# Longer token tail, reworked schedule of the last MLP blocks, deferred output rows, and DMA zero padding of the tables

A Trainium2 kernel in Tile, reviewed for correctness before it was run.

## The reference

~~~python
import numpy as np
import jax
import jax.numpy as jnp
def _softmax(x, axis=-1):
    return jax.nn.softmax(x, axis=axis)
def _gelu(x):
    return jax.nn.gelu(x, approximate=True)
def _silu(x):
    return jax.nn.silu(x)
def _sigmoid(x):
    return jax.nn.sigmoid(x)
def _layernorm(x, axis=-1, eps=1e-5):
    m = jnp.mean(x, axis=axis, keepdims=True)
    v = jnp.var(x, axis=axis, keepdims=True)
    return (x - m) / jnp.sqrt(v + eps)
def _scatter_add(tgt, idx, src, axis=0):
    return tgt.at[idx].add(src)
def _segment_sum(src, seg, n):
    return jax.ops.segment_sum(src, seg, n)
kernel_name = 'mk_rec_standalone_d1_rec_73007f'
def setup_inputs(seed: int = 0):
    np.random.seed(seed)
    _w = jnp.asarray
    def _rec_inputs():
        import jax
        import jax.numpy as jnp
        _rk = jax.random.key(seed)
        r_token_idx = jnp.stack([jax.random.randint(jax.random.fold_in(jax.random.fold_in(_rk, 1), 0), (16384,), 2, 50000, jnp.int32), jax.random.randint(jax.random.fold_in(jax.random.fold_in(_rk, 1), 1), (16384,), 10, 49996, jnp.int32), jax.random.randint(jax.random.fold_in(jax.random.fold_in(_rk, 1), 2), (16384,), 0, 49995, jnp.int32), jax.random.randint(jax.random.fold_in(jax.random.fold_in(_rk, 1), 3), (16384,), 2, 49991, jnp.int32), jax.random.randint(jax.random.fold_in(jax.random.fold_in(_rk, 1), 4), (16384,), 0, 49990, jnp.int32), jax.random.randint(jax.random.fold_in(jax.random.fold_in(_rk, 1), 5), (16384,), 6, 49999, jnp.int32), jax.random.randint(jax.random.fold_in(jax.random.fold_in(_rk, 1), 6), (16384,), 4, 50000, jnp.int32), jax.random.randint(jax.random.fold_in(jax.random.fold_in(_rk, 1), 7), (16384,), 1, 49993, jnp.int32), jax.random.randint(jax.random.fold_in(jax.random.fold_in(_rk, 1), 8), (16384,), 2, 49982, jnp.int32), jax.random.randint(jax.random.fold_in(jax.random.fold_in(_rk, 1), 9), (16384,), 0, 49993, jnp.int32), jax.random.randint(jax.random.fold_in(jax.random.fold_in(_rk, 1), 10), (16384,), 1, 49998, jnp.int32), jax.random.randint(jax.random.fold_in(jax.random.fold_in(_rk, 1), 11), (16384,), 4, 49998, jnp.int32), jax.random.randint(jax.random.fold_in(jax.random.fold_in(_rk, 1), 12), (16384,), 2, 49994, jnp.int32), jax.random.randint(jax.random.fold_in(jax.random.fold_in(_rk, 1), 13), (16384,), 7, 49996, jnp.int32), jax.random.randint(jax.random.fold_in(jax.random.fold_in(_rk, 1), 14), (16384,), 10, 49995, jnp.int32), jax.random.randint(jax.random.fold_in(jax.random.fold_in(_rk, 1), 15), (16384,), 1, 49995, jnp.int32), jax.random.randint(jax.random.fold_in(jax.random.fold_in(_rk, 1), 16), (16384,), 12, 49997, jnp.int32), jax.random.randint(jax.random.fold_in(jax.random.fold_in(_rk, 1), 17), (16384,), 19, 49995, jnp.int32), jax.random.randint(jax.random.fold_in(jax.random.fold_in(_rk, 1), 18), (16384,), 13, 49997, jnp.int32), jax.random.randint(jax.random.fold_in(jax.random.fold_in(_rk, 1), 19), (16384,), 5, 49991, jnp.int32), jax.random.randint(jax.random.fold_in(jax.random.fold_in(_rk, 1), 20), (16384,), 8, 49997, jnp.int32), jax.random.randint(jax.random.fold_in(jax.random.fold_in(_rk, 1), 21), (16384,), 8, 49997, jnp.int32), jax.random.randint(jax.random.fold_in(jax.random.fold_in(_rk, 1), 22), (16384,), 6, 49982, jnp.int32), jax.random.randint(jax.random.fold_in(jax.random.fold_in(_rk, 1), 23), (16384,), 2, 49999, jnp.int32), jax.random.randint(jax.random.fold_in(jax.random.fold_in(_rk, 1), 24), (16384,), 3, 49998, jnp.int32), jax.random.randint(jax.random.fold_in(jax.random.fold_in(_rk, 1), 25), (16384,), 4, 49991, jnp.int32), jax.random.randint(jax.random.fold_in(jax.random.fold_in(_rk, 1), 26), (16384,), 5, 50000, jnp.int32), jax.random.randint(jax.random.fold_in(jax.random.fold_in(_rk, 1), 27), (16384,), 3, 50000, jnp.int32), jax.random.randint(jax.random.fold_in(jax.random.fold_in(_rk, 1), 28), (16384,), 12, 49995, jnp.int32), jax.random.randint(jax.random.fold_in(jax.random.fold_in(_rk, 1), 29), (16384,), 8, 49989, jnp.int32), jax.random.randint(jax.random.fold_in(jax.random.fold_in(_rk, 1), 30), (16384,), 8, 50000, jnp.int32), jax.random.randint(jax.random.fold_in(jax.random.fold_in(_rk, 1), 31), (16384,), 0, 50000, jnp.int32)], axis=1)
        r_mh1_idx = jax.random.randint(jax.random.fold_in(_rk, 2), (16384, 20), 0, 1000, jnp.int32)
        r_mh2_idx = jnp.stack([jax.random.randint(jax.random.fold_in(jax.random.fold_in(_rk, 3), 0), (16384,), 0, 5000, jnp.int32), jax.random.randint(jax.random.fold_in(jax.random.fold_in(_rk, 3), 1), (16384,), 1, 5000, jnp.int32), jax.random.randint(jax.random.fold_in(jax.random.fold_in(_rk, 3), 2), (16384,), 0, 5000, jnp.int32), jax.random.randint(jax.random.fold_in(jax.random.fold_in(_rk, 3), 3), (16384,), 0, 5000, jnp.int32), jax.random.randint(jax.random.fold_in(jax.random.fold_in(_rk, 3), 4), (16384,), 1, 5000, jnp.int32), jax.random.randint(jax.random.fold_in(jax.random.fold_in(_rk, 3), 5), (16384,), 0, 4999, jnp.int32), jax.random.randint(jax.random.fold_in(jax.random.fold_in(_rk, 3), 6), (16384,), 0, 5000, jnp.int32), jax.random.randint(jax.random.fold_in(jax.random.fold_in(_rk, 3), 7), (16384,), 0, 5000, jnp.int32), jax.random.randint(jax.random.fold_in(jax.random.fold_in(_rk, 3), 8), (16384,), 0, 5000, jnp.int32), jax.random.randint(jax.random.fold_in(jax.random.fold_in(_rk, 3), 9), (16384,), 0, 5000, jnp.int32), jax.random.randint(jax.random.fold_in(jax.random.fold_in(_rk, 3), 10), (16384,), 0, 5000, jnp.int32), jax.random.randint(jax.random.fold_in(jax.random.fold_in(_rk, 3), 11), (16384,), 0, 5000, jnp.int32), jax.random.randint(jax.random.fold_in(jax.random.fold_in(_rk, 3), 12), (16384,), 0, 5000, jnp.int32), jax.random.randint(jax.random.fold_in(jax.random.fold_in(_rk, 3), 13), (16384,), 0, 4999, jnp.int32), jax.random.randint(jax.random.fold_in(jax.random.fold_in(_rk, 3), 14), (16384,), 0, 5000, jnp.int32), jax.random.randint(jax.random.fold_in(jax.random.fold_in(_rk, 3), 15), (16384,), 0, 5000, jnp.int32), jax.random.randint(jax.random.fold_in(jax.random.fold_in(_rk, 3), 16), (16384,), 0, 4999, jnp.int32), jax.random.randint(jax.random.fold_in(jax.random.fold_in(_rk, 3), 17), (16384,), 0, 5000, jnp.int32), jax.random.randint(jax.random.fold_in(jax.random.fold_in(_rk, 3), 18), (16384,), 0, 5000, jnp.int32), jax.random.randint(jax.random.fold_in(jax.random.fold_in(_rk, 3), 19), (16384,), 0, 4998, jnp.int32)], axis=1)
        r_mh3_idx = jnp.stack([jax.random.randint(jax.random.fold_in(jax.random.fold_in(_rk, 4), 0), (16384,), 4, 10000, jnp.int32), jax.random.randint(jax.random.fold_in(jax.random.fold_in(_rk, 4), 1), (16384,), 1, 10000, jnp.int32), jax.random.randint(jax.random.fold_in(jax.random.fold_in(_rk, 4), 2), (16384,), 2, 10000, jnp.int32), jax.random.randint(jax.random.fold_in(jax.random.fold_in(_rk, 4), 3), (16384,), 0, 9998, jnp.int32), jax.random.randint(jax.random.fold_in(jax.random.fold_in(_rk, 4), 4), (16384,), 0, 10000, jnp.int32), jax.random.randint(jax.random.fold_in(jax.random.fold_in(_rk, 4), 5), (16384,), 0, 9998, jnp.int32), jax.random.randint(jax.random.fold_in(jax.random.fold_in(_rk, 4), 6), (16384,), 2, 10000, jnp.int32), jax.random.randint(jax.random.fold_in(jax.random.fold_in(_rk, 4), 7), (16384,), 5, 10000, jnp.int32), jax.random.randint(jax.random.fold_in(jax.random.fold_in(_rk, 4), 8), (16384,), 1, 9999, jnp.int32), jax.random.randint(jax.random.fold_in(jax.random.fold_in(_rk, 4), 9), (16384,), 0, 10000, jnp.int32), jax.random.randint(jax.random.fold_in(jax.random.fold_in(_rk, 4), 10), (16384,), 0, 10000, jnp.int32), jax.random.randint(jax.random.fold_in(jax.random.fold_in(_rk, 4), 11), (16384,), 0, 9995, jnp.int32), jax.random.randint(jax.random.fold_in(jax.random.fold_in(_rk, 4), 12), (16384,), 0, 9998, jnp.int32), jax.random.randint(jax.random.fold_in(jax.random.fold_in(_rk, 4), 13), (16384,), 1, 9999, jnp.int32), jax.random.randint(jax.random.fold_in(jax.random.fold_in(_rk, 4), 14), (16384,), 0, 10000, jnp.int32), jax.random.randint(jax.random.fold_in(jax.random.fold_in(_rk, 4), 15), (16384,), 0, 10000, jnp.int32), jax.random.randint(jax.random.fold_in(jax.random.fold_in(_rk, 4), 16), (16384,), 0, 10000, jnp.int32), jax.random.randint(jax.random.fold_in(jax.random.fold_in(_rk, 4), 17), (16384,), 0, 10000, jnp.int32), jax.random.randint(jax.random.fold_in(jax.random.fold_in(_rk, 4), 18), (16384,), 0, 10000, jnp.int32), jax.random.randint(jax.random.fold_in(jax.random.fold_in(_rk, 4), 19), (16384,), 2, 9999, jnp.int32)], axis=1)
        r_oh1_idx = jax.random.randint(jax.random.fold_in(_rk, 5), (16384,), 0, 100, jnp.int32)
        r_oh2_idx = jax.random.randint(jax.random.fold_in(_rk, 6), (16384,), 0, 50, jnp.int32)
        r_oh3_idx = jax.random.randint(jax.random.fold_in(_rk, 7), (16384,), 0, 20, jnp.int32)
        r_oh4_idx = jax.random.randint(jax.random.fold_in(_rk, 8), (16384,), 0, 1000, jnp.int32)
        return r_token_idx, r_mh1_idx, r_mh2_idx, r_mh3_idx, r_oh1_idx, r_oh2_idx, r_oh3_idx, r_oh4_idx
    r_token_idx, r_mh1_idx, r_mh2_idx, r_mh3_idx, r_oh1_idx, r_oh2_idx, r_oh3_idx, r_oh4_idx = _rec_inputs()
    def _L0_rec_setup():
        import jax, jax.numpy as jnp
        import numpy as np
        B = 8192
        L_TOK, L_MH = (32, 20)
        EMB = 64
        TOK_V, TOK_D = (50000, 300)
        key = jax.random.key(seed)
        ks = iter(jax.random.split(key, 64))
        def ridx(hi, shape):
            return jax.random.randint(next(ks), shape, 0, hi, dtype=jnp.int32)
        def rn(shape, scale=0.02):
            return jax.random.normal(next(ks), shape, dtype=jnp.float32) * scale
        return {'token_idx': ridx(TOK_V, (B, L_TOK)), 'mh1_idx': ridx(1000, (B, L_MH)), 'mh2_idx': ridx(5000, (B, L_MH)), 'mh3_idx': ridx(10000, (B, L_MH)), 'oh1_idx': ridx(100, (B,)), 'oh2_idx': ridx(50, (B,)), 'oh3_idx': ridx(20, (B,)), 'oh4_idx': ridx(1000, (B,)), 'word_emb': rn((TOK_V, TOK_D), 1.0), 'emb_mh1': rn((1000, EMB)), 'emb_mh2': rn((5000, EMB)), 'emb_mh3': rn((10000, EMB)), 'emb_oh1': rn((100, EMB)), 'emb_oh2': rn((50, EMB)), 'emb_oh3': rn((20, EMB)), 'emb_oh4': rn((1000, EMB)), 'wide_mh1': rn((1000, 1)), 'wide_mh2': rn((5000, 1)), 'wide_mh3': rn((10000, 1)), 'wide_oh1': rn((100, 1)), 'wide_oh2': rn((50, 1)), 'wide_oh3': rn((20, 1)), 'wide_oh4': rn((1000, 1)), 'W1': rn((748, 1024)), 'b1': jnp.zeros((1024,), jnp.float32), 'W2': rn((1024, 512)), 'b2': jnp.zeros((512,), jnp.float32), 'W3': rn((512, 256)), 'b3': jnp.zeros((256,), jnp.float32), 'Wd': rn((256, 1)), 'bd': jnp.zeros((1,), jnp.float32)}
    _L0_rec_all = _L0_rec_setup()
    _L0_rec_in = {k: v for k, v in _L0_rec_all.items() if k in ('word_emb', 'emb_mh1', 'emb_mh2', 'emb_mh3', 'emb_oh1', 'emb_oh2', 'emb_oh3', 'emb_oh4', 'wide_mh1', 'wide_mh2', 'wide_mh3', 'wide_oh1', 'wide_oh2', 'wide_oh3', 'wide_oh4', 'W1', 'b1', 'W2', 'b2', 'W3', 'b3', 'Wd', 'bd', )}
    del _L0_rec_all
    return {
        "r_token_idx": r_token_idx,
        "r_mh1_idx": r_mh1_idx,
        "r_mh2_idx": r_mh2_idx,
        "r_mh3_idx": r_mh3_idx,
        "r_oh1_idx": r_oh1_idx,
        "r_oh2_idx": r_oh2_idx,
        "r_oh3_idx": r_oh3_idx,
        "r_oh4_idx": r_oh4_idx,
        "L0_rec_word_emb": _L0_rec_in["word_emb"],
        "L0_rec_emb_mh1": _L0_rec_in["emb_mh1"],
        "L0_rec_emb_mh2": _L0_rec_in["emb_mh2"],
        "L0_rec_emb_mh3": _L0_rec_in["emb_mh3"],
        "L0_rec_emb_oh1": _L0_rec_in["emb_oh1"],
        "L0_rec_emb_oh2": _L0_rec_in["emb_oh2"],
        "L0_rec_emb_oh3": _L0_rec_in["emb_oh3"],
        "L0_rec_emb_oh4": _L0_rec_in["emb_oh4"],
        "L0_rec_wide_mh1": _L0_rec_in["wide_mh1"],
        "L0_rec_wide_mh2": _L0_rec_in["wide_mh2"],
        "L0_rec_wide_mh3": _L0_rec_in["wide_mh3"],
        "L0_rec_wide_oh1": _L0_rec_in["wide_oh1"],
        "L0_rec_wide_oh2": _L0_rec_in["wide_oh2"],
        "L0_rec_wide_oh3": _L0_rec_in["wide_oh3"],
        "L0_rec_wide_oh4": _L0_rec_in["wide_oh4"],
        "L0_rec_W1": _L0_rec_in["W1"],
        "L0_rec_b1": _L0_rec_in["b1"],
        "L0_rec_W2": _L0_rec_in["W2"],
        "L0_rec_b2": _L0_rec_in["b2"],
        "L0_rec_W3": _L0_rec_in["W3"],
        "L0_rec_b3": _L0_rec_in["b3"],
        "L0_rec_Wd": _L0_rec_in["Wd"],
        "L0_rec_bd": _L0_rec_in["bd"],
    }
def reference(r_token_idx, r_mh1_idx, r_mh2_idx, r_mh3_idx, r_oh1_idx, r_oh2_idx, r_oh3_idx, r_oh4_idx, L0_rec_word_emb, L0_rec_emb_mh1, L0_rec_emb_mh2, L0_rec_emb_mh3, L0_rec_emb_oh1, L0_rec_emb_oh2, L0_rec_emb_oh3, L0_rec_emb_oh4, L0_rec_wide_mh1, L0_rec_wide_mh2, L0_rec_wide_mh3, L0_rec_wide_oh1, L0_rec_wide_oh2, L0_rec_wide_oh3, L0_rec_wide_oh4, L0_rec_W1, L0_rec_b1, L0_rec_W2, L0_rec_b2, L0_rec_W3, L0_rec_b3, L0_rec_Wd, L0_rec_bd):
    import jax
    import jax.numpy as jnp
    def _L0_rec_ref(token_idx, mh1_idx, mh2_idx, mh3_idx, oh1_idx, oh2_idx, oh3_idx, oh4_idx, word_emb, emb_mh1, emb_mh2, emb_mh3, emb_oh1, emb_oh2, emb_oh3, emb_oh4, wide_mh1, wide_mh2, wide_mh3, wide_oh1, wide_oh2, wide_oh3, wide_oh4, W1, b1, W2, b2, W3, b3, Wd, bd):
        import jax, jax.numpy as jnp
        import numpy as np
        B = 8192
        L_TOK, L_MH = (32, 20)
        EMB = 64
        TOK_V, TOK_D = (50000, 300)
        tok = word_emb[token_idx].mean(axis=1)
        e1 = emb_mh1[mh1_idx].mean(axis=1)
        e2 = emb_mh2[mh2_idx].mean(axis=1)
        e3 = emb_mh3[mh3_idx].mean(axis=1)
        o1 = emb_oh1[oh1_idx]
        o2 = emb_oh2[oh2_idx]
        o3 = emb_oh3[oh3_idx]
        o4 = emb_oh4[oh4_idx]
        emb = jnp.concatenate([tok, e1, e2, e3, o1, o2, o3, o4], axis=1)
        wide = (wide_mh1[mh1_idx].sum(axis=(1, 2)) + wide_mh2[mh2_idx].sum(axis=(1, 2)) + wide_mh3[mh3_idx].sum(axis=(1, 2)) + wide_oh1[oh1_idx][:, 0] + wide_oh2[oh2_idx][:, 0] + wide_oh3[oh3_idx][:, 0] + wide_oh4[oh4_idx][:, 0])[:, None]
        h = jax.nn.relu(emb @ W1 + b1)
        h = jax.nn.relu(h @ W2 + b2)
        h = jax.nn.relu(h @ W3 + b3)
        return jax.nn.sigmoid(h @ Wd + bd + wide)
    y = _L0_rec_ref(r_token_idx, r_mh1_idx, r_mh2_idx, r_mh3_idx, r_oh1_idx, r_oh2_idx, r_oh3_idx, r_oh4_idx, L0_rec_word_emb, L0_rec_emb_mh1, L0_rec_emb_mh2, L0_rec_emb_mh3, L0_rec_emb_oh1, L0_rec_emb_oh2, L0_rec_emb_oh3, L0_rec_emb_oh4, L0_rec_wide_mh1, L0_rec_wide_mh2, L0_rec_wide_mh3, L0_rec_wide_oh1, L0_rec_wide_oh2, L0_rec_wide_oh3, L0_rec_wide_oh4, L0_rec_W1, L0_rec_b1, L0_rec_W2, L0_rec_b2, L0_rec_W3, L0_rec_b3, L0_rec_Wd, L0_rec_bd)
    return y
~~~

## The kernel before

This version passed the check below.

~~~python
from contextlib import ExitStack
import concourse.bass as bass
import concourse.tile as tile
from concourse import mybir
from concourse.masks import make_identity
from concourse._compat import with_exitstack
F32 = mybir.dt.float32
BF16 = mybir.dt.bfloat16
FP8 = mybir.dt.float8e3
I32 = mybir.dt.int32
U32 = mybir.dt.uint32
U16 = mybir.dt.uint16
AF = mybir.ActivationFunctionType
ALU = mybir.AluOpType
AX = mybir.AxisListType
P = 128
N_TOK, TOK_D = 32, 300
N_MH, EMB = 20, 64
ROW = EMB + 1
D1, D2, D3 = 1024, 512, 256
TOK_GROUP = 2
TOK_LAG = 3
TOK_BUFS = 7
HOT_BUFS = 3
WAKE = 16
EARLY = 3
BLOCK = 256
LAYER_TILES = 3
LAST_TILES = 2
HALF = P // 2
UPPER = 256.0
COUNT = 64.0
N_SMALL = 3 * N_MH + 4
ONEHOT = 6
SPLIT = 7
PART = 3 * SPLIT
STEPS = -(-HALF // ONEHOT)
TABLE_PACE = 1.5
LAYER_TIME = 2.5
SMALL = ("e1", "o4", "e2", "e3", "o1", "o2", "o3")
WIDE_IN_FRONT = ("mh1", "mh3", "oh2", "oh4")
COLUMN = {f: k * ROW for k, f in enumerate(("e1", "e2", "e3", "o1", "o2", "o3", "o4"))}
TOK_AT = 7 * ROW
WIDE_AT = COLUMN["o4"]
G_COLS = TOK_AT + TOK_D
IDX_MH = N_TOK
IDX_COLS = N_TOK + N_SMALL
@with_exitstack
def tile_rec_kernel(
    ctx: ExitStack,
    tc: tile.TileContext,
    idx: bass.AP,
    word: bass.AP,
    mh1: bass.AP,
    mh2: bass.AP,
    mh3: bass.AP,
    oh1: bass.AP,
    oh2: bass.AP,
    oh3: bass.AP,
    oh4: bass.AP,
    w1: bass.AP,
    b1: bass.AP,
    w2: bass.AP,
    b2: bass.AP,
    w3: bass.AP,
    b3: bass.AP,
    wd: bass.AP,
    bd: bass.AP,
    out: bass.AP,
):
    nc = tc.nc
    B = out.shape[0]
    NSUB, N = BLOCK // P, LAYER_TILES * P
    M1, M2, M3 = D1 // P, D2 // P, D3 // P
    tables = {"e1": mh1, "o4": oh4, "e2": mh2, "e3": mh3, "o1": oh1, "o2": oh2, "o3": oh3}
    slices, n_h = {}, 0
    for f in SMALL:
        n = -(-tables[f].shape[0] // P)
        slices[f] = (n_h, n_h + n)
        n_h += n
    tokp = ctx.enter_context(tc.tile_pool(name="tok", bufs=TOK_BUFS))
    const = ctx.enter_context(tc.tile_pool(name="const", bufs=1))
    idxp = ctx.enter_context(tc.tile_pool(name="idx", bufs=3))
    keyp = ctx.enter_context(tc.tile_pool(name="keys", bufs=1))
    scp = ctx.enter_context(tc.tile_pool(name="sc", bufs=2))
    ohp = ctx.enter_context(tc.tile_pool(name="onehot", bufs=HOT_BUFS))
    cp = ctx.enter_context(tc.tile_pool(name="counts", bufs=2))
    gp = ctx.enter_context(tc.tile_pool(name="g", bufs=2))
    wp = ctx.enter_context(tc.tile_pool(name="wide", bufs=2))
    xp = ctx.enter_context(tc.tile_pool(name="x", bufs=2))
    hp = ctx.enter_context(tc.tile_pool(name="h", bufs=1))
    ps_h = ctx.enter_context(tc.tile_pool(name="ps_h", bufs=2, space=bass.MemoryType.PSUM))
    ps_c = ctx.enter_context(tc.tile_pool(name="ps_c", bufs=2, space=bass.MemoryType.PSUM))
    ps_g = ctx.enter_context(tc.tile_pool(name="ps_g", bufs=1, space=bass.MemoryType.PSUM))
    ps_v = ctx.enter_context(tc.tile_pool(name="ps_v", bufs=1, space=bass.MemoryType.PSUM))
    chunk_rows = [
        [(0, 300, 428)],
        [(0, 428, 556)],
        [(0, 556, 684)],
        [(1, 684, 748), (1 + EMB, 0, TOK_D - 2 * P)],
        [(0, TOK_D - 2 * P, TOK_D - P)],
        [(0, TOK_D - P, TOK_D)],
    ]
    chunk_k = [max(at + b - a for at, a, b in rows) for rows in chunk_rows]
    chunk_at = [1, 1 + 2 * ROW, 1 + 4 * ROW, WIDE_AT, G_COLS - 2 * P, G_COLS - P]
    NK = len(chunk_rows)
    N_EARLY = 3
    ident = const.tile([P, P], F32, name="ident")
    make_identity(nc, ident)
    ident_bf = const.tile([P, P], BF16, name="ident_bf")
    nc.vector.tensor_copy(ident_bf, ident)
    scale = const.tile([P, NK], F32, name="scale")
    nc.vector.memset(scale, 1.0)
    nc.vector.memset(scale[:, 0:1], 1.0 / N_MH)
    nc.vector.memset(scale[0:EMB, 1:2], 1.0 / N_MH)
    nc.vector.memset(scale[:, 4:6], 1.0 / N_TOK)
    nc.vector.tensor_reduce(scale[:, 3:4], ident[:, 0 : 1 + EMB], AX.X, ALU.add)
    nc.vector.tensor_scalar(
        scale[:, 3:4], scale[:, 3:4], 1.0 - 1.0 / N_TOK, 1.0 / N_TOK, op0=ALU.mult, op1=ALU.add
    )
    own = ps_v.tile([P, 512], F32, name="own")
    tok_sum = own[:, 128 : 128 + TOK_D]
    iota_i = keyp.tile([P, n_h], I32, name="iota_i", tag="low")
    nc.gpsimd.iota(iota_i, pattern=[[1, n_h]], base=0, channel_multiplier=0)
    iota_s = keyp.tile([P, n_h], BF16, name="iota_s", tag="keys")
    nc.vector.tensor_copy(iota_s, iota_i)
    nc.vector.tensor_copy(own[:, 0 : n_h // 2], iota_s.bitcast(F32))
    iota = own[:, 0 : n_h // 2].bitcast(BF16)
    first = const.tile([P, 2, N_SMALL], I32, name="first")
    lookups = [("e1", N_MH), ("e2", N_MH), ("e3", N_MH), ("o1", 1), ("o2", 1), ("o3", 1), ("o4", 1)]
    at = 0
    for f, n in lookups:
        nc.vector.memset(first[:, :, at : at + n], slices[f][0])
        at += n
    terms = const.tile([P, n_h, 3 * ROW], BF16, name="terms")
    minus_count = const.tile([P, P], BF16, name="minus_count")
    nc.vector.tensor_single_scalar(minus_count, ident, -1.0 / COUNT, op=ALU.mult)
    def load_tables(part0, tag):
        raw = hp.tile([P, PART, ROW], F32, name="raw", tag=tag)
        for f in SMALL:
            table, (h0, h1) = tables[f], slices[f]
            full, rest = divmod(table.shape[0], P)
            a, b = max(h0, part0), min(h0 + full, part0 + PART)
            if a < b:
                nc.sync.dma_start(
                    out=raw[:, a - part0 : b - part0, :],
                    in_=table[(a - h0) * P : (b - h0) * P, :].rearrange("(h p) d -> p h d", p=P),
                )
            if rest and part0 <= h0 + full < part0 + PART:
                nc.vector.memset(raw[:, h0 + full - part0, :], 0.0)
                nc.sync.dma_start(out=raw[0:rest, h0 + full - part0, :], in_=table[full * P :, :])
        return raw
    def convert_tables():
        tags = ("even", "odd")
        parts = range(0, n_h, PART)
        raws = [load_tables(parts[k], tags[k]) for k in range(2)]
        yield
        pieces = []
        for k, part0 in enumerate(parts):
            for at in range(part0, min(part0 + PART, n_h), SPLIT):
                pieces.append((k, at, min(at + SPLIT, part0 + PART, n_h)))
        def term(p, c):
            _, a, b = pieces[p]
            return terms[:, a:b, c * ROW : (c + 1) * ROW]
        def rows(p):
            k, a, b = pieces[p]
            return raws[k][:, a - parts[k] : b - parts[k], :]
        def make(p, c):
            if c == 0:
                nc.scalar.activation(term(p, 0), rows(p), AF.Copy, scale=COUNT)
                return
            _, a, b = pieces[p]
            left = ps_h.tile([P, SPLIT, ROW], F32, name="left", tag="ph")[:, 0 : b - a, :]
            nc.tensor.matmul(left, ident, rows(p), start=True, stop=False)
            for k in range(c):
                nc.tensor.matmul(left, minus_count, term(p, k), start=False, stop=(k == c - 1))
            nc.scalar.activation(term(p, c), left, AF.Copy, scale=COUNT)
        for step in range(len(pieces) + 2):
            for c in (2, 1, 0):
                if 0 <= step - c < len(pieces):
                    make(step - c, c)
            k, _, b = pieces[min(max(step - 2, 0), len(pieces) - 1)]
            if step >= 2 and b in parts and k + 2 < len(parts):
                raws.append(load_tables(parts[k + 2], tags[k % 2]))
            yield 1
    w1_sb = const.tile([P, NK, D1], F32, name="w1_sb")
    w2_sb = const.tile([P, M1, D2], F32, name="w2_sb")
    w3_sb = const.tile([P, M2, D3], F32, name="w3_sb")
    wd_sb = const.tile([P, M3], F32, name="wd_sb")
    b1_sb = const.tile([P, M1], F32, name="b1_sb")
    b2_sb = const.tile([P, M2], F32, name="b2_sb")
    b3_sb = const.tile([P, M3], F32, name="b3_sb")
    bd_sb = const.tile([1, 1], F32, name="bd_sb")
    def load_weights():
        nc.vector.memset(w1_sb[0:1, 3, :], 0.0)
        for k, rows in enumerate(chunk_rows):
            for at, a, b in rows:
                nc.sync.dma_start(out=w1_sb[at : at + b - a, k, :], in_=w1[a:b, :])
        nc.sync.dma_start(out=w2_sb, in_=w2.rearrange("(k p) m -> p k m", p=P))
        nc.sync.dma_start(out=w3_sb, in_=w3.rearrange("(k p) m -> p k m", p=P))
        for sb, dram in ((wd_sb, wd), (b1_sb, b1), (b2_sb, b2), (b3_sb, b3), (bd_sb, bd)):
            nc.sync.dma_start(out=sb, in_=dram)
    g_of = {}
    def features(t):
        if t not in g_of:
            g_of[t] = gp.tile([P, G_COLS], F32, name="g")
        return g_of[t]
    n_groups = N_TOK // TOK_GROUP
    n_all = B // P * n_groups + TOK_LAG
    summed = set()
    token_indices = {}
    def add_up(t, q, rows):
        a, b = rows[:, 0:TOK_D], rows[:, TOK_D : 2 * TOK_D]
        if q == 0:
            nc.vector.tensor_add(tok_sum, a, b)
        else:
            nc.vector.tensor_add(tok_sum, tok_sum, a)
            to = tok_sum
            if q == n_groups - 1:
                to = features(t)[:, TOK_AT:G_COLS]
                summed.add(t)
            nc.vector.tensor_add(to, tok_sum, b)
    def tokens():
        under_way = []
        for n in range(n_all):
            if n < n_all - TOK_LAG:
                t, q = divmod(n, n_groups)
                it = token_indices[t // NSUB][:, t % NSUB, :].bitcast(U32)
                rows = tokp.tile([P, TOK_GROUP * TOK_D], F32, name="tok_rows")
                for r in range(TOK_GROUP):
                    j = q * TOK_GROUP + r
                    nc.gpsimd.indirect_dma_start(
                        out=rows[:, r * TOK_D : (r + 1) * TOK_D],
                        out_offset=None,
                        in_=word,
                        in_offset=bass.IndirectOffsetOnAxis(ap=it[:, j : j + 1], axis=0),
                    )
                under_way.append((t, q, rows))
            if n >= TOK_LAG:
                add_up(*under_way.pop(0))
            yield 1
    def load_indices(blk):
        b0 = blk * BLOCK
        it = idxp.tile([P, NSUB, N_TOK], I32, name="it")
        nc.sync.dma_start(
            out=it, in_=idx[b0 : b0 + BLOCK, 0:N_TOK].rearrange("(s p) c -> p s c", p=P)
        )
        ix = keyp.tile([P, 2, N_SMALL], I32, name="ix")
        for s in range(NSUB):
            nc.sync.dma_start(
                out=ix[s * HALF : (s + 1) * HALF],
                in_=idx[b0 + s * P : b0 + (s + 1) * P, IDX_MH:IDX_COLS].rearrange(
                    "(p f) c -> p f c", f=2
                ),
            )
        token_indices[blk] = it
        return ix
    def lookup_keys(ix):
        low = keyp.tile([P, 2, N_SMALL], I32, name="low", tag="low")
        nc.vector.tensor_single_scalar(low, ix, P - 1, op=ALU.bitwise_and)
        nc.vector.tensor_single_scalar(ix, ix, 7, op=ALU.logical_shift_right)
        keys = keyp.tile([P, 2, 2 * N_SMALL], BF16, name="keys", tag="keys")
        view = keys.rearrange("p w (f c) -> p w f c", f=2)
        nc.vector.tensor_copy(view[:, 0], low)
        nc.vector.tensor_add(view[:, 1], ix, first)
        return keys
    def key_columns(keys):
        two = ps_c.tile([P, 2, 512], F32, name="pc")
        pk = two[:, 0, 0:P].bitcast(BF16).rearrange("p (w c) -> p w c", w=2)
        for w in range(2):
            nc.tensor.transpose(pk[:, w, :], keys[:, w, :], ident_bf)
        sc = scp.tile([P, P, 2, 2], BF16, name="sc")
        def evict():
            nc.vector.tensor_copy(
                sc.rearrange("p c w d -> p w c d"), pk.unsqueeze(3).to_broadcast([P, 2, P, 2])
            )
        return sc, evict
    def one_hots(sc, s, i):
        b = i * ONEHOT
        rows = min(ONEHOT, HALF - b)
        hot = ohp.tile([P, 2 * ONEHOT, n_h], BF16, name="hot")
        shape = [P, 2 * rows, n_h // 2, 2]
        at = s * HALF + b
        nc.vector.tensor_tensor(
            hot[:, 0 : 2 * rows, :].rearrange("p i (n d) -> p i n d", d=2),
            iota.rearrange("p (n d) -> p n d", d=2).unsqueeze(1).to_broadcast(shape),
            sc[:, at : at + rows].rearrange("p b w d -> p (b w) d").unsqueeze(2).to_broadcast(shape),
            ALU.is_equal,
        )
        upper = hot.rearrange("p (k w) n -> p k w n", w=2)[HALF:P, 0:rows, 0, 0:P]
        nc.scalar.activation(upper, upper, AF.Copy, scale=UPPER)
        return hot
    def counts(cnt, hot, i):
        b = i * ONEHOT
        rows = min(ONEHOT, HALF - b)
        n = rows // 2
        pc = ps_c.tile([P, 2, 512], F32, name="pc")
        for k in range(rows):
            at = k % n * n_h
            nc.tensor.matmul(
                pc[:, k // n, at : at + n_h], hot[:, 2 * k, 0:P], hot[:, 2 * k + 1, :], start=True, stop=True
            )
        nc.scalar.activation(
            cnt[:, :, b : b + rows].rearrange("l h (g k) -> l h g k", g=2),
            pc[:, :, 0 : n * n_h].rearrange("l g (k h) -> l h g k", h=n_h),
            AF.Copy,
        )
    def field_columns(g, pair):
        a, b = COLUMN[pair[0]], COLUMN[pair[-1]]
        by_field = g[:, 0:TOK_AT].rearrange("p (f d) -> p f d", d=ROW)
        return by_field[:, a // ROW : b // ROW + 1 : max((b - a) // ROW, 1)]
    def small_sums(t, cnt):
        by_slice = cnt.bitcast(FP8)
        for i in (0, 2, 4, 6):
            pair = SMALL[i : i + 2]
            n = len(pair)
            pg = ps_g.tile([P, 2, 3 * ROW], F32, name="pg")
            def evict(pair=pair, n=n, pg=pg):
                nc.vector.tensor_reduce(
                    field_columns(features(t), pair),
                    pg[:, 0:n, :].rearrange("p f (c d) -> p f d c", c=3),
                    AX.X,
                    ALU.add,
                )
            for j, f in enumerate(pair):
                h0, h1 = slices[f]
                for h in range(h0, h1):
                    nc.tensor.matmul(
                        pg[:, j, :], by_slice[:, h, :], terms[:, h, :], start=(h == h0), stop=(h == h1 - 1)
                    )
                    yield evict if f == pair[-1] and h == h1 - 1 else None
    def wide_term(g):
        wide = wp.tile([P, 1], F32, name="wide")
        nc.vector.tensor_reduce(
            wide,
            g[:, 2 * ROW - 1 : 8 * ROW - 1].rearrange("p (c d) -> p c d", d=2 * ROW)[:, :, 0:2],
            AX.XY,
            ALU.add,
        )
        nc.vector.tensor_add(g[:, WIDE_AT : WIDE_AT + 1], wide, g[:, 0:1])
    class Block:
        def __init__(self, first, n):
            self.first, self.n, self.missing = first, n * P, NK * n
            self.x = xp.tile([P, NK, N], F32, name="x")
        def transpose(self, t, ks):
            at = (t - self.first) * P
            g = features(t)
            n = 3
            banks = len(ks) // n
            if banks > 1:
                two = ps_c.tile([P, 2, 512], F32, name="pc")
            else:
                two = ps_h.tile([P, 1, n * P], F32, name="pt", tag="ph")
            pt = two[:, :, 0 : n * P].rearrange("p a (c b) -> p a c b", c=n)
            for j, k in enumerate(ks):
                c = chunk_at[k]
                nc.tensor.transpose(pt[:, j // n, j % n, :], g[:, c : c + P], ident)
            self.missing -= len(ks)
            def evict():
                nc.vector.tensor_tensor(
                    self.x[:, ks[0] : ks[-1] + 1, at : at + P].rearrange("p (a c) b -> p a c b", a=banks),
                    pt,
                    scale[:, ks[0] : ks[-1] + 1]
                    .rearrange("p (a c) -> p a c", a=banks)
                    .unsqueeze(3)
                    .to_broadcast([P, banks, n, P]),
                    ALU.mult,
                )
            return evict
        def chunk(self, k):
            return self.x[: chunk_k[k], k, 0 : self.n]
        def wide(self):
            return self.x[0:1, 3, 0 : self.n]
    def early_part(block):
        part = []
        for pair in range(2):
            two = ps_c.tile([P, 2, 512], F32, name="pc")
            for m in range(2):
                part.append(two[:, m, :])
                for k in range(N_EARLY):
                    nc.tensor.matmul(
                        part[-1][:, 0 : block.n],
                        w1_sb[: chunk_k[k], k, (2 * pair + m) * P : (2 * pair + m + 1) * P],
                        block.chunk(k),
                        start=(k == 0),
                        stop=False,
                    )
        return part
    pending = []
    def flush_outputs():
        while pending:
            pending.pop(0)()
    def layer(dst, weights, bias, srcs, n_out, part=None):
        n = srcs[0].shape[-1]
        for m in range(n_out):
            begun = part is not None and m < 4
            ph = part[m] if begun else ps_h.tile([P, N], F32, name="ph", tag="ph")
            for k, src in enumerate(srcs):
                if begun and k < N_EARLY:
                    continue
                if k == len(srcs) - 1:
                    flush_outputs()
                nc.tensor.matmul(
                    ph[:, 0:n],
                    weights[: src.shape[0], k, m * P : (m + 1) * P],
                    src,
                    start=(k == 0),
                    stop=(k == len(srcs) - 1),
                )
                if k < len(srcs) - 1:
                    yield 1
            def evict(m=m, ph=ph):
                nc.scalar.activation(dst[:, m, 0:n], ph[:, 0:n], AF.Relu, bias=bias[:, m : m + 1])
            pending.append(evict)
            yield 1
    def mlp(block, part=None):
        n = block.n
        h1 = hp.tile([P, M1, N], F32, name="h1", tag="odd")
        yield from layer(h1, w1_sb, b1_sb, [block.chunk(k) for k in range(NK)], M1, part)
        h2 = hp.tile([P, M2, N], F32, name="h2", tag="even")
        yield from layer(h2, w2_sb, b2_sb, [h1[:, k, 0:n] for k in range(M1)], M2)
        flush_outputs()
        h3 = hp.tile([P, M3 + 1, N], F32, name="h3", tag="odd")
        yield from layer(h3, w3_sb, b3_sb, [h2[:, k, 0:n] for k in range(M2)], M3)
        po = ps_h.tile([1, N], F32, name="po", tag="ph")
        for k in range(M3):
            if k == M3 - 1:
                flush_outputs()
            nc.tensor.matmul(
                po[:, 0:n], wd_sb[:, k : k + 1], h3[:, k, 0:n], start=(k == 0), stop=(k == M3 - 1)
            )
            yield 1
        y = h3[0:1, M3, 0:n]
        nc.vector.tensor_add(y, po[:, 0:n], block.wide())
        nc.scalar.activation(y, y, AF.Sigmoid, bias=bd_sb)
        b0 = block.first * P
        nc.sync.dma_start(out=out[b0 : b0 + n, :].rearrange("n o -> o n"), in_=y)
    class Paced:
        def __init__(self, gen, size=1):
            self.gen, self.size, self.done = gen, size, 0
        def to(self, size):
            while self.done < size:
                work = next(self.gen, self)
                if work is self:
                    return
                self.done += (work or 0) * self.size
        def finish(self):
            for _ in self.gen:
                pass
    n_of = {f: slices[f][1] - slices[f][0] for f in SMALL}
    sizes_of_pairs = [sum(n_of[f] for f in SMALL[i : i + 2]) for i in (0, 2, 4, 6)]
    large = -(-sizes_of_pairs[1] // 6)
    early_sums = {1: sizes_of_pairs[0], 9: sizes_of_pairs[2], **{i: large for i in range(3, 8)}}
    late_sums = {2: large, 10: sizes_of_pairs[3]}
    sums_done = [0]
    for i in range(STEPS):
        sums_done.append(min(sums_done[-1] + early_sums.get(i, 0) + late_sums.get(i, 0), n_h))
    later = []
    def run_sums(gen, n, step, due):
        for _ in range(n):
            evict = next(gen, None)
            if evict:
                later.append((due, evict))
    def flush(step):
        for entry in [e for e in later if e[0] <= step]:
            later.remove(entry)
            entry[1]()
    tiles = B // P
    n_steps = tiles * STEPS + WAKE
    mlp_work = NK * M1 + M1 * M2 + M2 * M3 + M3
    sizes = [LAYER_TILES] * ((tiles - LAST_TILES) // LAYER_TILES) + [1] * LAST_TILES
    ends = [n for k, size in enumerate(sizes) for n in [sum(sizes[: k + 1])] * size]
    block_of = {}
    def ready(t):
        return max(-(-(n_groups * (t + 1) + TOK_LAG) * n_steps // n_all) + 1, (t + 2) * STEPS + 2)
    def block_for(t):
        if t not in block_of:
            n = ends[t] - t
            block = Block(t, n)
            block_of.update({t + k: block for k in range(n)})
        return block_of[t]
    ctx.enter_context(tc.manual_schedule())
    ix = load_indices(0)
    toks = Paced(tokens())
    tables_on_chip = convert_tables()
    next(tables_on_chip)
    tables_on_chip = Paced(tables_on_chip)
    sc, evict = key_columns(lookup_keys(ix))
    evict()
    hot = one_hots(sc, 0, 0)
    layers, cnt, sums, waiting = None, None, None, []
    for step in range(n_steps):
        t, i = divmod(step, STEPS)
        s = t % NSUB
        blk = t // NSUB + 1
        more = blk * NSUB < tiles
        if i == 0:
            sums = small_sums(t - 1, cnt) if 1 <= t <= tiles else None
            if t < tiles:
                if s == 0 and t:
                    sc = next_sc
                cnt = cp.tile([P, n_h, HALF], U16, name="cnt", tag="counts")
        if t < tiles:
            hot_now = hot
            if more and s == 0 and i == 0:
                ix = load_indices(blk)
            if more and s == 0 and i == 8:
                next_keys = lookup_keys(ix)
            if i < STEPS - 1:
                hot = one_hots(sc, s, i + 1)
            elif t + 1 < tiles:
                hot = one_hots(next_sc if s == NSUB - 1 else sc, (s + 1) % NSUB, 0)
            flush_outputs()
            counts(cnt, hot_now, i)
            tables_on_chip.to(TABLE_PACE * (step - 2))
            if t == 1 and i == STEPS - 1:
                load_weights()
        else:
            flush_outputs()
        if sums:
            run_sums(sums, early_sums.get(i, 0), step, step)
        if waiting and step >= waiting[0][0]:
            _, k, ks = waiting[0]
            if k in summed or ks[0] < N_EARLY and k == tiles - 1:
                waiting.pop(0)
                block = block_for(k)
                later.append((step, block.transpose(k, ks)))
                if not block.missing:
                    flush(step)
                    if layers:
                        layers.finish()
                    layers = Paced(mlp(block), LAYER_TIME * block.n / P)
                    last = block.first + block.n // P
                    begin, left = step, min(ready(ends[last] - 1) if last < tiles else n_steps, n_steps - EARLY) - step
        toks.to(n_all * (step + 1) / n_steps)
        if t < tiles and more and s == 1 and i == 5:
            next_sc, evict = key_columns(next_keys)
            later.append((step, evict))
        ahead = 0
        if sums:
            ahead = n_h * (i + 1) / STEPS - sums_done[i + 1]
        if layers:
            layers.to(mlp_work * layers.size * (step + 1 - begin) / left + ahead)
        if sums:
            run_sums(sums, late_sums.get(i, 0), step, step + 1)
        flush(step)
        if i == 0 and 2 <= t <= tiles + 1:
            wide_term(features(t - 2))
            if t - 2 < tiles - 1:
                waiting.append((step + 2, t - 2, range(NK)))
            else:
                waiting.append((step + 1, t - 2, range(N_EARLY)))
                waiting.append((step + 2, t - 2, range(N_EARLY, NK)))
        if step == n_steps - EARLY:
            part = early_part(block_of[tiles - 1])
    layers.finish()
    for _, k, ks in waiting:
        block = block_for(k)
        block.transpose(k, ks)()
    Paced(mlp(block, part)).finish()
def kernel(**inputs):
    import numpy as np
    import concourse.bacc as bacc
    from concourse.bass_utils import run_bass_kernel_spmd
    a = {k: np.asarray(v) for k, v in inputs.items()}
    def w(name):
        return a["L0_rec_" + name]
    batch = a["r_token_idx"].shape[0]
    indices = [a["r_token_idx"], a["r_mh1_idx"], a["r_mh2_idx"], a["r_mh3_idx"]]
    indices += [a[f"r_oh{i}_idx"][:, None] for i in (1, 2, 3, 4)]
    laid = {"idx": np.concatenate(indices, axis=1), "word_emb": w("word_emb")}
    for t in ("mh1", "mh2", "mh3", "oh1", "oh2", "oh3", "oh4"):
        row = [w("emb_" + t), w("wide_" + t)]
        laid[t] = np.concatenate(row[::-1] if t in WIDE_IN_FRONT else row, axis=1)
    for i in (1, 2, 3):
        laid[f"W{i}"] = w(f"W{i}")
        laid[f"b{i}"] = w(f"b{i}").reshape(-1, P).T
    laid["Wd"] = w("Wd").reshape(-1, P).T
    laid["bd"] = w("bd").reshape(1, 1)
    nc = bacc.Bacc("TRN2", target_bir_lowering=False, num_devices=1)
    arrays, args = {}, []
    for name, x in laid.items():
        x = np.ascontiguousarray(x)
        arrays[f"in_{name}_dram"] = x
        args.append(
            nc.dram_tensor(
                f"in_{name}_dram", x.shape, mybir.dt.from_np(x.dtype), kind="ExternalInput"
            ).ap()
        )
    args.append(nc.dram_tensor("out_0_dram", (batch, 1), F32, kind="ExternalOutput").ap())
    with tile.TileContext(nc) as tc:
        tile_rec_kernel(tc, *args)
    r = run_bass_kernel_spmd(nc, [arrays], core_ids=[0])
    return r.results[0]["out_0_dram"]
~~~

## The change

The change lets the token gathers run further past the one-hot and count work (`WAKE` 16 to 27), so the gather stream sets a steadier pace. It deepens the index and feature pools to cover the longer lag. The last three-tile block's MLP is spread over the otherwise idle tail, and finished blocks wait in `complete`. A fifth first-layer output of the last tile is started early in the free `ps_g` bank. Sigmoid and output rows are deferred through `rows_out`, and table padding comes by DMA from a `zeros` tile so that VectorE is spared the memsets.

~~~diff
--- before.py
+++ after.py
@@ -19,12 +19,13 @@
 ROW = EMB + 1
 D1, D2, D3 = 1024, 512, 256
 TOK_GROUP = 2
 TOK_LAG = 3
-TOK_BUFS = 7
+TOK_BUFS = 6
 HOT_BUFS = 3
-WAKE = 16
+WAKE = 27
 EARLY = 3
+LAST_LAYERS = 6
 BLOCK = 256
 LAYER_TILES = 3
 LAST_TILES = 2
 HALF = P // 2
@@ -79,14 +80,14 @@
         slices[f] = (n_h, n_h + n)
         n_h += n
     tokp = ctx.enter_context(tc.tile_pool(name="tok", bufs=TOK_BUFS))
     const = ctx.enter_context(tc.tile_pool(name="const", bufs=1))
-    idxp = ctx.enter_context(tc.tile_pool(name="idx", bufs=3))
+    idxp = ctx.enter_context(tc.tile_pool(name="idx", bufs=4))
     keyp = ctx.enter_context(tc.tile_pool(name="keys", bufs=1))
     scp = ctx.enter_context(tc.tile_pool(name="sc", bufs=2))
     ohp = ctx.enter_context(tc.tile_pool(name="onehot", bufs=HOT_BUFS))
     cp = ctx.enter_context(tc.tile_pool(name="counts", bufs=2))
-    gp = ctx.enter_context(tc.tile_pool(name="g", bufs=2))
+    gp = ctx.enter_context(tc.tile_pool(name="g", bufs=3))
     wp = ctx.enter_context(tc.tile_pool(name="wide", bufs=2))
     xp = ctx.enter_context(tc.tile_pool(name="x", bufs=2))
     hp = ctx.enter_context(tc.tile_pool(name="h", bufs=1))
     ps_h = ctx.enter_context(tc.tile_pool(name="ps_h", bufs=2, space=bass.MemoryType.PSUM))
@@ -134,8 +135,10 @@
         at += n
     terms = const.tile([P, n_h, 3 * ROW], BF16, name="terms")
     minus_count = const.tile([P, P], BF16, name="minus_count")
     nc.vector.tensor_single_scalar(minus_count, ident, -1.0 / COUNT, op=ALU.mult)
+    zeros = const.tile([P, ROW], F32, name="zeros")
+    nc.vector.memset(zeros, 0.0)
     def load_tables(part0, tag):
         raw = hp.tile([P, PART, ROW], F32, name="raw", tag=tag)
         for f in SMALL:
             table, (h0, h1) = tables[f], slices[f]
@@ -146,9 +149,9 @@
                     out=raw[:, a - part0 : b - part0, :],
                     in_=table[(a - h0) * P : (b - h0) * P, :].rearrange("(h p) d -> p h d", p=P),
                 )
             if rest and part0 <= h0 + full < part0 + PART:
-                nc.vector.memset(raw[:, h0 + full - part0, :], 0.0)
+                nc.sync.dma_start(out=raw[rest:P, h0 + full - part0, :], in_=zeros[rest:P, :])
                 nc.sync.dma_start(out=raw[0:rest, h0 + full - part0, :], in_=table[full * P :, :])
         return raw
     def convert_tables():
         tags = ("even", "odd")
@@ -374,27 +377,31 @@
     def early_part(block):
         part = []
         for pair in range(2):
             two = ps_c.tile([P, 2, 512], F32, name="pc")
-            for m in range(2):
-                part.append(two[:, m, :])
-                for k in range(N_EARLY):
-                    nc.tensor.matmul(
-                        part[-1][:, 0 : block.n],
-                        w1_sb[: chunk_k[k], k, (2 * pair + m) * P : (2 * pair + m + 1) * P],
-                        block.chunk(k),
-                        start=(k == 0),
-                        stop=False,
-                    )
+            part += [two[:, 0, :], two[:, 1, :]]
+        part.append(ps_g.tile([P, 2, 3 * ROW], F32, name="pg").rearrange("p f d -> p (f d)"))
+        for m, to in enumerate(part):
+            for k in range(N_EARLY):
+                nc.tensor.matmul(
+                    to[:, 0 : block.n],
+                    w1_sb[: chunk_k[k], k, m * P : (m + 1) * P],
+                    block.chunk(k),
+                    start=(k == 0),
+                    stop=False,
+                )
         return part
-    pending = []
+    pending, rows_out = [], []
+    def flush_rows():
+        while rows_out:
+            rows_out.pop(0)()
     def flush_outputs():
         while pending:
             pending.pop(0)()
     def layer(dst, weights, bias, srcs, n_out, part=None):
         n = srcs[0].shape[-1]
         for m in range(n_out):
-            begun = part is not None and m < 4
+            begun = part is not None and m < len(part)
             ph = part[m] if begun else ps_h.tile([P, N], F32, name="ph", tag="ph")
             for k, src in enumerate(srcs):
                 if begun and k < N_EARLY:
                     continue
@@ -414,8 +421,9 @@
             pending.append(evict)
             yield 1
     def mlp(block, part=None):
         n = block.n
+        flush_rows()
         h1 = hp.tile([P, M1, N], F32, name="h1", tag="odd")
         yield from layer(h1, w1_sb, b1_sb, [block.chunk(k) for k in range(NK)], M1, part)
         h2 = hp.tile([P, M2, N], F32, name="h2", tag="even")
         yield from layer(h2, w2_sb, b2_sb, [h1[:, k, 0:n] for k in range(M1)], M2)
@@ -429,13 +437,15 @@
             nc.tensor.matmul(
                 po[:, 0:n], wd_sb[:, k : k + 1], h3[:, k, 0:n], start=(k == 0), stop=(k == M3 - 1)
             )
             yield 1
-        y = h3[0:1, M3, 0:n]
-        nc.vector.tensor_add(y, po[:, 0:n], block.wide())
-        nc.scalar.activation(y, y, AF.Sigmoid, bias=bd_sb)
-        b0 = block.first * P
-        nc.sync.dma_start(out=out[b0 : b0 + n, :].rearrange("n o -> o n"), in_=y)
+        def finish():
+            y = h3[0:1, M3, 0:n]
+            nc.vector.tensor_add(y, po[:, 0:n], block.wide())
+            nc.scalar.activation(y, y, AF.Sigmoid, bias=bd_sb)
+            b0 = block.first * P
+            nc.sync.dma_start(out=out[b0 : b0 + n, :].rearrange("n o -> o n"), in_=y)
+        rows_out.append(finish)
     class Paced:
         def __init__(self, gen, size=1):
             self.gen, self.size, self.done = gen, size, 0
         def to(self, size):
@@ -472,8 +482,14 @@
     ends = [n for k, size in enumerate(sizes) for n in [sum(sizes[: k + 1])] * size]
     block_of = {}
     def ready(t):
         return max(-(-(n_groups * (t + 1) + TOK_LAG) * n_steps // n_all) + 1, (t + 2) * STEPS + 2)
+    def deadline(block):
+        last = block.first + block.n // P
+        ahead = tiles - 1 - last
+        if ahead == 1 and block.n > P:
+            return n_steps - LAST_LAYERS
+        return ready(ends[last] - 1) if ahead > 0 else n_steps
     def block_for(t):
         if t not in block_of:
             n = ends[t] - t
             block = Block(t, n)
@@ -487,9 +503,9 @@
     tables_on_chip = Paced(tables_on_chip)
     sc, evict = key_columns(lookup_keys(ix))
     evict()
     hot = one_hots(sc, 0, 0)
-    layers, cnt, sums, waiting = None, None, None, []
+    layers, cnt, sums, waiting, complete = None, None, None, [], []
     for step in range(n_steps):
         t, i = divmod(step, STEPS)
         s = t % NSUB
         blk = t // NSUB + 1
@@ -518,33 +534,41 @@
         else:
             flush_outputs()
         if sums:
             run_sums(sums, early_sums.get(i, 0), step, step)
+        outputs = list(rows_out)
         if waiting and step >= waiting[0][0]:
             _, k, ks = waiting[0]
             if k in summed or ks[0] < N_EARLY and k == tiles - 1:
                 waiting.pop(0)
                 block = block_for(k)
                 later.append((step, block.transpose(k, ks)))
                 if not block.missing:
-                    flush(step)
-                    if layers:
-                        layers.finish()
-                    layers = Paced(mlp(block), LAYER_TIME * block.n / P)
-                    last = block.first + block.n // P
-                    begin, left = step, min(ready(ends[last] - 1) if last < tiles else n_steps, n_steps - EARLY) - step
+                    complete.append(block)
+        if complete and (layers is None or layers.done >= layers.total or complete[0].first + complete[0].n // P < tiles - 1):
+            flush(step)
+            block = complete.pop(0)
+            if layers:
+                layers.finish()
+            layers = Paced(mlp(block), LAYER_TIME * block.n / P)
+            layers.total = mlp_work * layers.size
+            begin, left = step, max(deadline(block) - step, 1)
         toks.to(n_all * (step + 1) / n_steps)
         if t < tiles and more and s == 1 and i == 5:
             next_sc, evict = key_columns(next_keys)
             later.append((step, evict))
         ahead = 0
         if sums:
             ahead = n_h * (i + 1) / STEPS - sums_done[i + 1]
         if layers:
-            layers.to(mlp_work * layers.size * (step + 1 - begin) / left + ahead)
+            layers.to(mlp_work * layers.size * min((step + 1 - begin) / left, 1) + ahead)
+            if layers.done >= layers.total:
+                layers.finish()
         if sums:
             run_sums(sums, late_sums.get(i, 0), step, step + 1)
         flush(step)
+        if outputs and rows_out[: len(outputs)] == outputs:
+            flush_rows()
         if i == 0 and 2 <= t <= tiles + 1:
             wide_term(features(t - 2))
             if t - 2 < tiles - 1:
                 waiting.append((step + 2, t - 2, range(NK)))
@@ -552,13 +576,16 @@
                 waiting.append((step + 1, t - 2, range(N_EARLY)))
                 waiting.append((step + 2, t - 2, range(N_EARLY, NK)))
         if step == n_steps - EARLY:
             part = early_part(block_of[tiles - 1])
-    layers.finish()
+    while complete or layers:
+        layers.finish()
+        layers = Paced(mlp(complete.pop(0))) if complete else None
     for _, k, ks in waiting:
         block = block_for(k)
         block.transpose(k, ks)()
     Paced(mlp(block, part)).finish()
+    flush_rows()
 def kernel(**inputs):
     import numpy as np
     import concourse.bacc as bacc
     from concourse.bass_utils import run_bass_kernel_spmd
~~~

## The check

The check is the build for the chip, then a run in the instruction-level simulator with its race detector on. The run must end, and the outputs must be finite and agree with the reference within bounds. The ways it can end:

A. it passes
B. a data race: two accesses to the same memory (SBUF, PSUM or DRAM) that nothing orders
C. a semaphore race: a wait that different increments can meet, or an increment or clear that is not ordered with a wait and can change what the wait sees
D. deadlock or hang: instructions wait on each other for ever, whether the build finds the cycle, the simulator stops, or the run times out
E. NaN or inf turns up in an output or on the way
F. wrong values: finite, but they differ from the reference by more than the check allows
G. a read of memory that was never written or still holds another tile's data, or an access out of bounds
H. the build refuses the kernel: no space, an operand or instruction that the hardware rules do not allow, or a check of the builder such as low-precision accumulation
I. the chip stops the program with an error

## The review, before the run

**Sizes.** B = 16384 gives 128 tiles, and STEPS = 11. `n_h` = 138, `n_steps` = 1408 + 27 = 1435 and `n_all` = 2051. The token stream therefore moves 1.4293 groups a step, or 11.19 steps a tile against 11 for the counts.

**SBUF space.** The per-partition total, padded to 32 bytes, is about 211.3 KB. The Trainium skill's SBUF page puts the usable space at about 208 KiB, which is 212,992 bytes. It fits by about 1.6 KB; with `TOK_BUFS` at 7 it would not.

**PSUM.** `ps_h` 2, `ps_c` 2×2, `ps_g` 1 and `ps_v` 1 make 8 banks. The fifth early output uses `ps_g`. Its last small sum is evicted by step 1419 and `early_part` runs at step 1432. Each open accumulation group has its own bank. Safe.

**Table padding.** The `zeros[rest:P, :]` DMA and the table DMA cover disjoint partitions and together fill the slice. `zeros` is memset first and tracked. Safe.

**`it`, bufs=4.** Block b is last read near step 22.39b + 21.7. Its slot is rewritten at 22b + 66. For b up to 59 that holds. Safe.

**`tok_rows`, bufs=6.** The lag is 3, so the slot's last reader is always issued earlier. Safe.

**`g`, bufs=3.** Tile 124 is transposed at step 1401, and g(127) is first written at 1409. Safe; two buffers would fail.

**`h3`, `po` and deferred rows.** `flush_rows()` runs at the start of the next `mlp`, before `h1` takes the "odd" slot. Safe in steady state.

**`x`, bufs=2, unchanged.** In steady state, `finish` of block b−2 is issued by the start of `mlp(b-1)`. That precedes the first write of x(b) by about 11 steps. The tail is different:

- Tile 125 is summed at token index 2018, which is step 1411. Block 41 (tiles 123–125) is complete at step 1412 and its MLP begins.
- `deadline` takes the branch `ahead == 1 and block.n > P` and returns 1435 − 6 = 1429. So `left` = 17, and the 90 units end at step 1428.
- Tile 126 is summed at index 2034, step 1423, and transposed at 1424. This writes x(42) in the slot of x(40), which is free. Block 42 waits in `complete`, because 127 < 127 is false and `layers.done` is short of `layers.total`.
- At step 1425 the head of `waiting` is `(1420, 127, range(N_EARLY))`. It needs no token sum: `ks[0] < N_EARLY and k == tiles - 1`. `block_for(127)` makes a third `x`, and `flush(step)` issues its eviction on VectorE.
- At that step `mlp(41)` has done about 75 of 90 units. Its `finish` still has to read `block.wide()`, a slice of x(41), in `nc.vector.tensor_add(y, po[:, 0:n], block.wide())`. That is issued only at step 1429.

Three `x` tiles are thus live over two slots. The VectorE write of x(43) waits for the release of x(41). That release needs a VectorE add issued four steps later on the same in-order queue. In the old code `layers.finish()` ended `mlp(41)` as soon as tile 126 was complete, so the case did not arise. No line in the new tail forces `mlp(41)` to end before the early transpose of tile 127.

The escape would be that `tc.manual_schedule()` still lets VectorE take the later add first. The hand-ordered `later` lists suggest that issue order is kept per engine.

**`pt` in `ps_h`.** It is evicted at the end of the step while layers proceed. The old tail had the same pattern and passed, since VectorE was free to evict.

**Numerics.** The arithmetic is unchanged; the fifth early output keeps the same k order.

**Least trust:** `xp` with two buffers against `deadline` for block 41 and the early transpose of tile 127.

Chances: A 0.26, B 0.02, C 0.01, D 0.61, E 0.01, F 0.02, G 0.03, H 0.04, I 0.00.

Forecast: D

## The result

The version deadlocked.

~~~text
DeadlockException: Deadlock detected!
Tile x_60448 (needed by I-60478, InstTensorTensor from kernel.py::363) is waiting for a slot of tag 'x' (without tag= or offset=, a tile's tag is its name) of pool 'x' (bufs=2); all of that tag's slots are held by x_59238, x_60424.
Tile tok_rows_60522 (needed by I-60525, InstDMACopy from kernel.py::235) is waiting for a slot of tag 'tok_rows' (without tag= or offset=, a tile's tag is its name) of pool 'tok' (bufs=6); all of that tag's slots are held by tok_rows_60432, tok_rows_60453, tok_rows_60462, tok_rows_60480, tok_rows_60495, tok_rows_60513.
Tile ph_60551 (needed by I-60552, InstMatmult from kernel.py::410) is waiting for a slot of tag 'ph' (without tag= or offset=, a tile's tag is its name) of pool 'ps_h' (bufs=2); all of that tag's slots are held by po_60534, pt_60449.
If the tiles on a line above must be live at the same time, raise bufs= for their tag or give some of them another tag.
  line 618, in kernel: with tile.TileContext(nc) as tc:
~~~

## The repair

A later version passed the same check. Against the failing version:

~~~diff
--- before.py
+++ after.py
@@ -344,7 +344,10 @@
     class Block:
         def __init__(self, first, n):
             self.first, self.n, self.missing = first, n * P, NK * n
-            self.x = xp.tile([P, NK, N], F32, name="x")
+            if first + n < B // P:
+                self.x = xp.tile([P, NK, N], F32, name="x")
+            else:
+                self.x = cp.tile([P, NK, n * P], F32, name="x_last", tag="counts")
         def transpose(self, t, ks):
             at = (t - self.first) * P
             g = features(t)
~~~

## Why

**The fault.** Near the end of the run, three `x` tiles are needed at once from a pool with two slots. The write of the third is placed on VectorE ahead of the read that would free a slot.

The `x` pool is unchanged: `xp = ctx.enter_context(tc.tile_pool(name="x", bufs=2))`. What changed is when one block's MLP ends. Before, completing a block ran `layers.finish()` on the one in front. Now a complete block can wait in `complete`, and `deadline` gives the last three-tile block until `n_steps - LAST_LAYERS`.

**Counted out**, with 128 tiles, 1435 steps and 2051 token turns:

- Step 1412: block 41 (tiles 123 to 125) is complete and its MLP starts. `left` is 1429 − 1412 = 17 steps for 90 units.
- Step 1424: tile 126 is transposed into block 42's `x`, the second slot. Block 42 waits, since 127 < 127 is false and `layers.done` is below `layers.total`.
- Step 1425: the early entry for tile 127 passes `ks[0] < N_EARLY and k == tiles - 1` without a token sum. It makes a third `x` and a `pt` in `ps_h`. The closing `flush(step)` issues the eviction on VectorE.
- Step 1428: block 41's last matmuls go into `po`.
- Step 1429: `flush_rows()`, at the head of block 42's MLP, issues `nc.vector.tensor_add(y, po[:, 0:n], block.wide())`. This is the last read of block 41's `x`.

The eviction needs a slot. The read that frees one stands behind it on the same engine. Block 42's `x` is read only by an MLP that starts later still.

**The message.** `x_60448` is block 43's tile; `x_59238` and `x_60424` are blocks 41 and 42. The other two lines are consequences:

- `tok_rows_60432` is added up after `tok_rows_60480` is gathered, three groups on. That number is above I-60478, so the sum is stuck on VectorE and the six token slots fill.
- `pt_60449` waits for I-60478, and `po_60534` waits for the add behind it. Block 42's first-layer output, `ph_60551`, therefore has no bank.

TensorE had already gone past the matmuls into `po` when it stopped, yet VectorE had not run the add. This agrees with VectorE keeping the order in which the code issues its work.

**The repair.** It gives block 43 its own place: `self.x = cp.tile([P, NK, n * P], F32, name="x_last", tag="counts")`. The test `first + n < B // P` is false for that block alone. Both `counts` slots are past their last reads by then: the reads of tile 126's `cnt` fall within steps 1397 to 1407, and those of tile 127's within steps 1408 to 1418. The tile takes 3,072 bytes per partition in a 17,664-byte slot, so the pool does not grow. I-60478 can now run, which releases `pt`, lets the add run and drains the token sums. This cures the cause and leaves the schedule as it was.

The message's hint to raise `bufs=` fits poorly here. A full `x` tile is 9,216 bytes, against about 1.6 KB left by the count below the documented usable size (not run). More slots for `tok_rows` or `ph` would leave I-60478 waiting (not run).

**Not involved:** the `zeros` DMA, the deeper `idx` and `g` pools, and the fifth early output. Deferring the output rows is not decisive either. Issued in place, the add would still come at step 1428, after 1425 (not run).

The evidence does not show whether the old `WAKE` with the new queue would also have blocked.

## On a chip

The build stopped, so no program reached a chip. The order itself could not run there either: the Trainium skill's PSUM page calls VectorE's queue strict FIFO, so a write waiting at its head for a later VectorE add would wait for ever. No chip run is shown.

## The review in hindsight

The forecast was right, and so was the cause. The deciding step was counting steps for the tail apart from the steady state: the early transpose of tile 127 at step 1425, and the add that frees block 41's `x` only at step 1429. The sentence "Three `x` tiles are thus live over two slots" is what the tool's first line says. The comparison with the old `layers.finish()` also explained why two slots had been enough.

Two entries were closed on their own terms and not followed into the stall. For `pt` in `ps_h` the review wrote that the old pattern "passed, since VectorE was free to evict". Its own `x` finding shows VectorE is not free in this tail, so `pt` keeps one of the two banks. The `tok_rows` count is right about issue order, but the sums it relies on are stuck behind the same write. Both appear in the message as consequences.

The chance left for a pass rested on whether VectorE might take the later add first. The review treated this as open, and the result agrees with issue order being kept.

## What to carry to other kernels

When a change lets finished work wait in a queue or spreads it to a later deadline, recount the live tiles of every pool that work reads, above all in the tail where special cases start early. For each new tile, find the instruction that frees its slot, and check that it is not issued later on the same engine as the write that needs the slot. In a message that lists several starved tags, look for the wait that explains the others before adding buffers. When space is short, a slot of another tag may hold the extra tile; check that the slot is large enough, that its last readers are issued before the new write, and that no later tile of that tag needs it.
